# A change to a kernel

A Trainium2 kernel in raw Bass. Each change is traced through the code before it is run; then its result is given, and at the end why.

## The inputs

From the reference program:

~~~python
kernel_name = 'mk_adaln_d1_jaxref_r8_3485e0'
~~~

The reference program's inputs, by name, type and shape:

~~~text
L0_attn_hidden_states: float32 [8, 512, 256]
L0_attn_W_qkvz: float32 [12288, 256]
L0_attn_W_ba: float32 [64, 256]
L0_attn_conv_w: float32 [8192, 1, 4]
L0_attn_dt_bias: float32 [32]
L0_attn_A_log: float32 [32]
L0_attn_norm_weight: float32 [128]
L0_attn_W_out: float32 [256, 4096]
L0_ffn_gate_W: float32 [6, 256]
L0_ffn_W1: float32 [6, 256, 176]
L0_ffn_b1: float32 [6, 176]
L0_ffn_W2: float32 [6, 176, 256]
L0_ffn_b2: float32 [6, 256]
L0_c: float32 [8, 256]
L0_wmod: float32 [256, 1536]
~~~

## The kernel

This version passes the check below. Parts that the changes do not touch are left out, as marked.

~~~python
from contextlib import ExitStack
import numpy as np
import concourse.bass as bass
from concourse import mybir
FP = mybir.dt.float32
BF = mybir.dt.bfloat16
U32 = mybir.dt.uint32
ALU = mybir.AluOpType
ACT = mybir.ActivationFunctionType
AX = mybir.AxisListType
P = 128
B, S, D = 8, 512, 256
KT = D // P
KH, VH, DH = 16, 32, 128
CH = 64
NC = S // CH
NIT = B * KH
E, F = 6, 176
FH = F // 2
TAPS = 4
MODS = 6 * KT
SHIFT_A, SCALE_A, GATE_A, SHIFT_B, SCALE_B, GATE_B = range(0, MODS, KT)
BIG = 1e30
LEVELS = 6
Q_G, Q_BETA, Q_EG, Q_W, Q_GL0, Q_GL1 = range(6)
NQ = 6
# ... lines 27 to 33 stand in the diff
    for n, w in const_columns():
        if n == name:
            return at, w
        at += w
    raise KeyError(name)
CONSTS = sum(w for _, w in const_columns())
def constants():
    r, m = np.arange(P)[:, None], np.arange(P)[None, :]
    f = np.arange(CH)[None, :]
    t = r % CH
# ... lines 44 to 50 stand in the diff
        "mask": np.concatenate(masks, axis=1),
    }
    return np.concatenate([np.asarray(parts[n], np.float32) for n, _ in const_columns()], axis=1)
def over(ap, shape):
    return ap.unsqueeze(2).to_broadcast(shape)
def each(ap, n):
    return ap.unsqueeze(1).to_broadcast([ap.shape[0], n, ap.shape[1]])
def wait(eng, sem, value):
    if not (isinstance(value, int) and value <= 1):
        eng.wait_ge(sem, value)
def modulation_and_gates(nc, io, scratch, const):
    with ExitStack() as ctx:
        def sb(name, shape, dt=FP):
            return ctx.enter_context(nc.sbuf_tensor(name, shape, dt))
# ... lines 65 to 99 left out
        passed = sem("passed1")
# ... lines 101 to 103 left out
        def _(sp):
            for counted in (centred, gates_out, h_out):
                sp.sem_inc(counted, 1)
            sp.dma_start(const["all"], io["consts"]).then_inc(consts_in, 16)
            sp.dma_start(const["norm_w"], io["norm_w"]).then_inc(consts_in, 16)
# ... lines 109 to 113 left out
            with sp.Fori(0, B) as b:
                sp.wait_ge(centred, b + 1)
                sp.sem_inc(passed, 1)
                sp.dma_start(x[:], io["x"][b]).then_inc(x_in, 16)
                sp.wait_ge(h_done, (b + 1) * 2)
                sp.sem_inc(passed, 1)
                sp.dma_start(scratch["h"][b], h[:]).then_inc(h_out, 16)
                sp.wait_ge(row_done, b + 1)
                sp.sem_inc(passed, 1)
# ... lines 123 to 125 left out
                sp.sem_inc(passed, 1)
                sp.wait_ge(beta_done, (b + 1) * 3)
                sp.sem_inc(passed, 1)
# ... lines 129 to 131 left out
                sp.sem_inc(passed, 1)
                sp.wait_ge(gates_out, (b + 1) * 32 + 1)
                sp.sem_inc(passed, 1)
        @block.scalar
        def _(act):
            act.wait_ge(consts_in, 7 * 16)
            act.activation(silu_c[:], cond[:], ACT.Silu).then_inc(silu_done, 1)
            act.activation(rate[:], a_log[:], ACT.Exp).then_inc(rate_done, 1)
            with act.Fori(0, B) as b:
                act.wait_ge(centred, b + 2)
                act.activation(xsq[:], xc[:], ACT.Square).then_inc(squared, 1)
# ... lines 143 to 165 left out
        def _(dve):
            dve.wait_ge(mod_mm, 1)
            mod_v = const["mod"]
            dve.tensor_copy(mod_t[:], p_mod[:, 0:MODS * B].rearrange("p (m b) -> p m b", b=B)).then_inc(mod_done, 1)
            dve.wait_ge(mod_done, 1)
            k = 1
            for at in (SCALE_A, SCALE_B):
                dve.tensor_scalar(mod_t[:, at:at + KT], mod_t[:, at:at + KT], 1.0, None, ALU.add).then_inc(mod_done, 1)
                k += 1
            for at in (GATE_A, GATE_B):
                g = mod_t[:, at:at + KT]
                dve.wait_ge(mod_done, k)
                dve.tensor_scalar(neg[:], g, -1.0, None, ALU.mult).then_inc(mod_done, 1)
# ... lines 179 to 182 left out
                dve.tensor_scalar(g, g, 0.0, 2.0, ALU.is_ge, ALU.mult).then_inc(mod_done, 1)
                k += 1
                dve.wait_ge(mod_done, k)
                dve.tensor_scalar(g, g, -1.0, None, ALU.add).then_inc(mod_done, 1)
                k += 1
                dve.wait_ge(mod_done, k)
                dve.scalar_tensor_tensor(g, neg[:], 0.25, g, ALU.max, ALU.mult).then_inc(mod_done, 1)
# ... lines 190 to 194 left out
            with dve.Fori(0, B) as b:
                dve.wait_ge(mean_mm, b + 1)
                dve.tensor_tensor(xc[:], x[:], each(p_mean[:], KT), ALU.subtract).then_inc(centred, 1)
                dve.tensor_copy(modb[:], mod_v[:, b, :]).then_inc(h_done, 1)
                dve.wait_ge(var_mm, b + 1)
                dve.tensor_scalar(std[:], p_var[:], 1e-5, None, ALU.add).then_inc(var_eps, 1)
                dve.wait_ge(std_done, b + 1)
                dve.reciprocal(std[:], std[:]).then_inc(beta_done, 1)
                dve.wait_ge(beta_done, b * 3 + 1)
                dve.tensor_tensor(xc[:], xc[:], each(std[:], KT), ALU.mult).then_inc(beta_done, 1)
# ... lines 205 to 212 left out
                dve.tensor_tensor(aa[:], raw_a, over(dt_b[:], [P, KH, NC]), ALU.add).then_inc(a_dt, 1)
                dve.wait_ge(exp_a, b + 1)
                dve.tensor_scalar(ea[:], ea[:], 1.0, None, ALU.add).then_inc(ea1, 1)
                dve.wait_ge(exp_b, b + 1)
                dve.tensor_scalar(eb[:], eb[:], 1.0, None, ALU.add).then_inc(graw_done, 1)
                dve.wait_ge(log_a, b + 1)
                dve.scalar_tensor_tensor(aa[:], aa[:], 0.0, ea[:], ALU.max, ALU.add).then_inc(graw_done, 1)
                dve.wait_ge(graw_done, b * 3 + 2)
                dve.scalar_tensor_tensor(graw[:].rearrange("p (k c) -> p k c", c=NC), aa[:], -1.0,
                                         over(rate[:], [P, KH, NC]), ALU.mult, ALU.mult).then_inc(graw_done, 1)
# ... lines 223 to 227 left out
                dve.tensor_tensor(gtail[:], p_g[:, P:2 * P], gcum[:], ALU.subtract).then_inc(gcum_done, 1)
# ... lines 229 to 231 left out
        def _(pe):
# ... lines 233 to 239 left out
            with pe.Fori(0, B) as b:
# ... lines 241 to 262 left out
                pe.transpose(p_t[:, 0:P], gcum[:], const["ident"]).then_inc(row_mm, 1)
def attention(nc, io, scratch, const):
    PK, PQ, PV0, PV1, PZ0, PZ1 = range(6)
    with ExitStack() as ctx:
        def sb(name, shape, dt=FP):
            return ctx.enter_context(nc.sbuf_tensor(name, shape, dt))
# ... lines 269 to 274 left out
        w_in, hid = two("w_in", [P, KT, 6 * P]), two("hid", [P, KT, S])
        w_out, taps = two("w_out", [P, 2, D]), two("taps", [P, 4, TAPS])
        g_row, g_col = two("g_row", [P, NC, CH]), two("g_col", [P, NQ, NC])
        pre = sb("pre", [P, 4, PAD + S])
        conv = sb("conv", [P, 4, S])
        kkq = two("kkq", [P, NC, 3 * CH])
        v_t = sb("v_t", [P, NC, 2, CH])
# ... lines 282 to 294 stand in the diff
        attn = two("attn", [P, NC, P])
        a_full, a_half = sb("a_full", [P, NC, P]), sb("a_half", [P, NC, P], BF)
        k_tok, v_tok = two("k_tok", [P, NC, P]), two("v_tok", [P, NC, P])
# ... lines 298 to 304 stand in the diff
        vw = sb("vw", [P, 2 * DH])
        o_tok, o_nrm = sb("o_tok", [P, NC, DH]), sb("o_nrm", [P, NC, DH])
        o_junk, o_ss, o_sc = sb("o_junk", [P, DH]), sb("o_ss", [P, NC]), sb("o_sc", [P, NC])
        h_t = sb("h_t", [P, 2, S])
        y_acc = sb("y_acc", [P, KT * S])
        p_proj = [pb(f"p_proj{n}", 1) for n in range(2)]
        p_prep = pb("p_prep", 2)
# ... lines 312 to 321 stand in the diff
        fed = [sem("fed0"), sem("fed1")]
        w_fed = [sem("w_fed0"), sem("w_fed1")]
        init, y_zero, y_store = sem("init"), sem("y_zero"), sem("y_store")
        passed = sem("passed")
        FED = 6 * 16
        block = ctx.enter_context(nc.Block())
        class Step:
            def __init__(self, number, parity, round_):
                self.number, self.p, self.round = number, parity, round_
            def at(self, name, k, back=0):
                return (self.number - back) * counts[name] + k + 1
            def wait(self, eng, name, k=None, back=0):
# ... lines 334 to 360 stand in the diff
        def _(sp):
            def feed(j, b, kh, parity):
                for name in ("proj", "pre_done", "tap", "gsm", "dec_in"):
                    wait(sp, s[name], (j - 1) * counts[name] + 1)
                    sp.sem_inc(passed, 1)
                sp.dma_start(w_in[parity][:], io["w_in"][kh]).then_inc(fed[parity], 16)
                sp.dma_start(hid[parity][:], scratch["h"][b]).then_inc(fed[parity], 16)
                sp.dma_start(taps[parity][:], io["taps"][kh]).then_inc(fed[parity], 16)
                sp.dma_start(g_col[parity][:].rearrange("p q c -> p (q c)"), scratch["gates"][b, kh])\
                  .then_inc(fed[parity], 16)
                for hh in range(2):
                    row = scratch["rows"][b, hh, kh, :]
                    sp.dma_start(g_row[parity][hh * CH:(hh + 1) * CH, :, :].rearrange("p c f -> p (c f)"),
                                 row.partition_broadcast(CH)).then_inc(fed[parity], 16)
                wait(sp, s["y_out"], j - 1 + 1)
                sp.sem_inc(passed, 1)
                sp.dma_start(w_out[parity][:], io["w_out"][kh]).then_inc(w_fed[parity], 16)
            feed(0, 0, 0, 0)
            feed(1, 0, 1, 1)
            with sp.Fori(1, KH // 2) as k2:
                feed(k2 * 2, 0, k2 * 2, 0)
                feed(k2 * 2 + 1, 0, k2 * 2 + 1, 1)
            with sp.Fori(1, B) as b:
# ... lines 384 to 392 stand in the diff
            def emit(name, t, n):
                p = t.p
                if name == "P":
                    if n == 0:
                        pe.wait_ge(fed[p], (t.round + 1) * FED)
                    if n < 2:
                        t.wait(pe, "z_done", n + 1, back=1)
                    else:
                        t.wait(pe, "pre_done", n - 1)
                    for kt in range(KT):
                        last = pe.matmul(p_proj[n % 2][:], w_in[p][:, kt, n * P:(n + 1) * P], hid[p][:, kt, :],
                                         start=(kt == 0), stop=(kt == KT - 1))
# ... lines 405 to 431 stand in the diff
                    last.then_inc(s["vt_mm"], 1)
                elif name == "L":
                    t.wait(pe, "a_hf")
                    t.wait(pe, "k_tok_done")
                    for c in range(NC):
                        last = pe.matmul(p_prep[:, c * CH:(c + 1) * CH], a_half[:, c, :], eye_h[:],
                                         start=True, stop=True)
                    last.then_inc(s["q_mm"], 1)
                elif name == "M":
                    t.wait(pe, "y_done", n)
# ... lines 442 to 451 left out
                elif name == "Y":
                    t.wait(pe, "q_done", n + 1)
                    t.wait(pe, "xbd", n)
                    for c in range(NC):
                        last = pe.matmul(p_prep[:, c * CH:(c + 1) * CH], x_bd[:, c, :], q_h[:, c, :],
                                         start=True, stop=True)
                    last.then_inc(s["y_mm"], 1)
                elif name == "E":
                    y = (y0, y1)[n - 1]
                    if n == 1:
# ... lines 462 to 470 stand in the diff
                        t.wait(pe, "xbd", 5)
                        for c in range(NC):
                            last = pe.transpose(p_x[:, c * P:(c + 1) * P], y_bd[:, c, :], ident_h[:])
                        last.then_inc(s["x_mm"], 1)
                elif name == "N":
                    t.wait(pe, "e_done", n)
                    t.wait(pe, "xbd", 6)
                    for c in range(NC):
                        last = pe.matmul(p_prep[:, c * CH:(c + 1) * CH], x_bd[:, c, :], e_h[:, c, :],
                                         start=True, stop=True)
                    last.then_inc(s["n_mm"], 1)
# ... lines 482 to 487 left out
                elif name == "b":
                    if n == 0:
                        t.wait(pe, "inv_done")
                        t.wait(pe, "v_tok_done")
# ... lines 492 to 512 left out
                elif name == "ON":
                    t.wait(pe, "o_nrm_done")
                    t.wait(pe, "v_tok_done", back=-1)
# ... lines 516 to 518 left out
                elif name == "OY":
                    t.wait(pe, "h_done")
                    pe.wait_ge(w_fed[p], (t.round + 1) * 16)
# ... lines 522 to 528 left out
        def _(act):
            act.wait_ge(init, 1)
            def emit(name, t, n):
                p = t.p
                if name == "P" and n < 4:
                    t.wait(act, "proj", n + 1)
                    act.activation(pre[:, n, PAD:], p_proj[n % 2][:], ACT.Copy)
                    act.activation(conv[:, n, :], p_proj[n % 2][:], ACT.Copy, scale=taps[p][:, n, PAD:PAD + 1])\
                       .then_inc(s["pre_done"], 1)
                elif name == "P":
                    t.wait(act, "proj", n + 1)
                    t.wait(act, "h_done", back=2)
                    act.activation(z_t[p][:, n - 4, :], p_proj[n % 2][:], ACT.Silu).then_inc(s["z_done"], 1)
                elif name == "G":
                    t.wait(act, "dec_in", 3)
                    t.wait(act, "attn_done", back=1)
# ... lines 545 to 566 stand in the diff
                    act.activation(mat(k_tok[p]), p_prep[:], ACT.Copy).then_inc(s["k_tok_done"], 1)
                elif name == "VT":
                    t.wait(act, "vt_mm")
                    t.wait(act, "gsm", 7)
                    t.wait(act, "r_done", back=2)
                    t.wait(act, "t_mm", back=2)
                    for c in range(NC):
                        last = act.activation(v_tok[p][:, c, :], p_out[:, c * P:(c + 1) * P], ACT.Copy,
                                              scale=cnk[:, c:c + 1])
                    last.then_inc(s["v_tok_done"], 1)
# ... lines 577 to 580 left out
                elif name == "a" and n > 0:
                    t.wait(act, "s_mm", n)
                    t.wait(act, "o_done", n)
                    for hh in range(2):
                        half = slice(hh * CH, (hh + 1) * CH)
# ... lines 586 to 588 left out
                elif name == "b":
# ... lines 590 to 596 left out
                    act.activation(vx[:], p_b[:, 0:DH], ACT.Copy).then_inc(s["vx_done"], 1)
                elif name == "c":
                    t.wait(act, "o_done", n + 1)
                    act.activation(o_junk[:], o_tok[:, n, :], ACT.Square, accum_out=o_ss[:, n:n + 1])\
                       .then_inc(s["osq"], 1)
            loop(act, emit)
        @block.vector
        def _(dve):
            dve.wait_ge(init, 1)
            eye = const["eye"]
# ... lines 607 to 636 stand in the diff
                        last = dve.tensor_tensor(attn[p][half, :, half], kk[half, :, CH:P], dec_t[half], ALU.mult)
                    last.then_inc(s["attn_done"], 1)
                elif name == "KT":
                    t.wait(dve, "a_bd")
                    t.wait(dve, "q_mm", back=1)
                    for hh in range(2):
                        half = slice(hh * CH, (hh + 1) * CH)
                        last = dve.tensor_copy(a_half[half, :, half], a_full[half, :, half])
                    last.then_inc(s["a_hf"], 1)
                elif name in ("L", "M"):
                    t.wait(dve, "q_mm", n + 1)
                    t.wait(dve, "y_mm", n - 1 if n else 0)
                    dve.tensor_tensor(q_h[:], p_prep[:, 0:512].rearrange("p (c f) -> p c f", f=CH),
                                      each(const["mask"][:, n * CH:(n + 1) * CH], NC), ALU.mult)\
                       .then_inc(s["q_done"], 1)
                    if name == "L":
                        t.wait(dve, "q_done", 1)
                        t.wait(dve, "q_mm", back=1)
                        dve.tensor_tensor(y_h[:], q_h[:], each(eye_h[:], NC), ALU.add).then_inc(s["y_done"], 1)
                        spread(t, 1, y_h)
                elif name == "Y":
# ... lines 658 to 672 stand in the diff
                    dve.tensor_tensor(y1[:], p_prep[:, 0:512].rearrange("p (c f) -> p c f", f=CH), y0[:],
                                      ALU.add).then_inc(s["y1_done"], 1)
                elif name == "N":
                    t.wait(dve, "n_mm", 2)
                    t.wait(dve, "t_mm", back=2)
                    for hh in range(2):
                        half = slice(hh * CH, (hh + 1) * CH)
                        last = dve.tensor_tensor(inv_t[p][half, :, half],
                                                 p_prep[half, 0:512].rearrange("p (c f) -> p c f", f=CH),
                                                 y1[half], ALU.add)
                    last.then_inc(s["inv_done"], 1)
                elif name == "a" and n > 0:
                    t.wait(dve, "s_mm", n)
                    t.wait(dve, "t_mm", n)
                    if n == 1:
                        t.wait(dve, "v_tok_done")
                        t.wait(dve, "gsm")
                    for hh in range(2):
                        half = slice(hh * CH, (hh + 1) * CH)
# ... lines 692 to 695 left out
                elif name == "b" and n < NC - 1:
                    t.wait(dve, "t_mm", n + 1)
                    t.wait(dve, "u_mm", n)
                    dve.tensor_scalar(vw[CH:P, DH:2 * DH], p_b[CH:P, 0:DH], cols[p][CH:P, C_W, n:n + 1], None,
                                      ALU.mult).then_inc(s["vw1"], 1)
                elif name == "c":
                    if n < NC - 1:
                        t.wait(dve, "u_mm", n + 1)
                        if n == 0:
                            dve.tensor_copy(state[1][:], p_a[:, 2 * DH:4 * DH]).then_inc(s["s_done"], 1)
                        else:
                            t.wait(dve, "s_done", n)
                            t.wait(dve, "s_mm", n)
                            for hh in range(2):
                                at = slice(hh * DH, (hh + 1) * DH)
                                last = dve.scalar_tensor_tensor(
                                    state[(n + 1) % 2][:, at], state[n % 2][:, at],
                                    cols[p][:, C_GL0 + hh, n:n + 1], p_a[:, (2 + hh) * DH:(3 + hh) * DH],
                                    ALU.mult, ALU.add)
                            last.then_inc(s["s_done"], 1)
                    t.wait(dve, "o_mm", n + 1)
                    if n == 0:
                        t.wait(dve, "o_nrm_done", back=1)
                        dve.tensor_copy(o_tok[:, 0, :], p_b[:, DH:2 * DH]).then_inc(s["o_done"], 1)
                    else:
# ... lines 721 to 726 stand in the diff
                    t.wait(dve, "y_out", back=1)
                    for hh in range(2):
                        last = dve.scalar_tensor_tensor(
                            h_t[:, hh, :].rearrange("p (c i) -> p c i", i=CH),
                            p_out[:].rearrange("p (c h i) -> p c h i", h=2, i=CH)[:, :, hh, :], const["norm_w"],
                            z_t[p][:, hh, :].rearrange("p (c i) -> p c i", i=CH), ALU.mult, ALU.mult)
                    last.then_inc(s["h_done"], 1)
                elif name == "OY":
                    t.wait(dve, "y_out")
                    t.wait(dve, "y_added", back=1)
                    dve.wait_ge(y_zero, t.sample + 1)
                    dve.tensor_tensor(y_acc[:], p_out[:], y_acc[:], ALU.add).then_inc(s["y_added"], 1)
            def spread(t, n, y):
                t.wait(dve, "y_done", n)
                for hh in range(2):
# ... lines 742 to 755 stand in the diff
                pool.sem_inc(counted, 1)
            for tile in (a_full, attn[0], attn[1], inv_t[0], inv_t[1]):
                pool.memset(tile[:], 0.0)
            for tile in (a_half, y_bd):
                pool.memset(tile[:], 0.0)
# ... lines 761 to 768 stand in the diff
            pool.wait_ge(init, 1)
            def emit(name, t, n):
                p = t.p
                if name == "G":
                    pool.wait_ge(fed[p], (t.round + 1) * FED)
                    pool.tensor_tensor(diff[:], g_row[p][:], over(g_col[p][:, Q_G, :], [P, NC, CH]), ALU.subtract)\
                        .then_inc(s["dec_in"], 1)
                    t.wait(pool, "dec_in", 1)
                    t.wait(pool, "dec", back=1)
                    pool.tensor_tensor(low[:], diff[:], each(const["bound_t"], NC), ALU.add)\
# ... lines 779 to 850 stand in the diff
                        .then_inc(s["o_nrm_done"], 1)
            def after_sample(b):
                pool.wait_ge(s["y_added"], (b + 1) * KH + 1)
                pool.dma_start(scratch["y"][b], y_acc[:]).then_inc(y_store, 16)
                pool.wait_ge(y_store, (b + 1) * 16)
                pool.sem_inc(passed, 1)
                pool.memset(y_acc[:], 0.0).then_inc(y_zero, 1)
            loop(pool, emit, after_sample)
def experts(nc, io, scratch, const):
    with ExitStack() as ctx:
        def sb(name, shape, dt=FP):
            return ctx.enter_context(nc.sbuf_tensor(name, shape, dt))
# ... lines 863 to 876 left out
        b1 = [sb(f"b1_{k}", [FH, 2]) for k in range(2)]
        b2 = [sb(f"b2_{k}", [P, KT]) for k in range(2)]
# ... lines 879 to 891 left out
        passed = sem("passed2")
# ... lines 893 to 895 left out
        def _(sp):
            for counted in (out_done, out_sent):
                sp.sem_inc(counted, 1)
            sp.dma_start(w_gate[:], io["w_gate"]).then_inc(gate_in, 16)
            with sp.Fori(0, B) as b:
                sp.wait_ge(out_done, b * 2 + 1)
                sp.sem_inc(passed, 1)
# ... lines 903 to 905 left out
                sp.sem_inc(passed, 1)
                for k in range(2):
# ... lines 908 to 910 left out
                    sp.dma_start(b1[k][:], io["b1"][e]).then_inc(w_got, 16)
                    sp.dma_start(b2[k][:], io["b2"][e]).then_inc(w_got, 16)
                sp.wait_ge(out_done, (b + 1) * 2 + 1)
                sp.sem_inc(passed, 1)
                sp.dma_start(io["out"][b], out_t[:]).then_inc(out_sent, 16)
            sp.wait_ge(out_sent, B * 16 + 1)
        @block.scalar
        def _(act):
            with act.Fori(0, B) as b:
                act.wait_ge(centred, b + 1)
                act.activation(xsq[:], xc[:], ACT.Square).then_inc(squared, 1)
# ... lines 922 to 932 left out
        def _(dve):
            dve.memset(logit[:], -BIG)
            with dve.Fori(0, B) as b:
                dve.wait_ge(x_in, (b + 1) * 32)
                dve.tensor_copy(modb[:], const["mod"][:, b, :]).then_inc(mod_got, 1)
# ... lines 938 to 943 left out
                dve.tensor_tensor(xc[:], x[:], each(p_mean[:], KT), ALU.subtract).then_inc(centred, 1)
                dve.wait_ge(var_mm, b + 1)
                dve.tensor_scalar(std[:], p_var[:], 1e-5, None, ALU.add).then_inc(var_eps, 1)
                dve.wait_ge(std_done, b + 1)
                dve.reciprocal(std[:], std[:]).then_inc(normed, 1)
                dve.wait_ge(normed, b * 2 + 1)
                dve.tensor_tensor(xc[:], xc[:], each(std[:], KT), ALU.mult).then_inc(normed, 1)
# ... lines 951 to 958 left out
                dve.tensor_scalar(logit[:, 0:E], p_gate[0:1, 0:E], 1.0 / S, None, ALU.mult).then_inc(gstep, 1)
# ... lines 960 to 962 left out
                dve.tensor_scalar(stat[:, 1:2], stat[:, 0:1], -1.0, None, ALU.mult).then_inc(gstep, 1)
                dve.wait_ge(exp_done, b + 1)
                dve.reciprocal(stat[:, 3:4], stat[:, 2:3]).then_inc(gstep, 1)
# ... lines 966 to 1032 left out
def build(nc, io):
# ... lines 1034 to 1039 left out
    with ExitStack() as ctx:
        consts = ctx.enter_context(nc.sbuf_tensor("consts", [P, CONSTS], FP))
        norm_w = ctx.enter_context(nc.sbuf_tensor("norm_w", [P, 1], FP))
        mod = ctx.enter_context(nc.sbuf_tensor("mod", [P, B, MODS], FP))
        const = {"all": consts[:], "norm_w": norm_w[:], "mod": mod}
# ... lines 1045 to 1052 left out
def kernel(L0_attn_hidden_states, L0_attn_W_qkvz, L0_attn_W_ba, L0_attn_conv_w, L0_attn_dt_bias, L0_attn_A_log,
# ... lines 1054 to 1065 left out
    taps = arr(L0_attn_conv_w)[mixed, 0].transpose(0, 2, 1, 3)
# ... lines 1067 to 1069 left out
        return np.repeat(arr(v).reshape(KH, 2).T, CH, axis=0)
# ... lines 1071 to 1092 left out
~~~

## The check

Each version is built for the chip and then run in the instruction-level simulator with its race detector on. The run must end, and the outputs must be finite and agree with the reference within bounds. A version can fail by a data race, a semaphore race, a deadlock, NaN or inf, wrong values, a read of memory that it has not written, or a refusal by the build. The simulator fills memory that was never written with NaN and refuses most reads of bytes that still belong to an earlier tile. The race detector takes semaphore waits and drains, with what follows from them, as order. Queue order serves between TensorE's matmuls and transposes, except in the row-tile case below; on another engine it does not order a compute instruction's write after an earlier compute instruction's read, whatever the distance. It also counts as data races, when nothing orders them, two engines on one PSUM bank and 32-partition quadrant, reads included; two matmuls from different row tiles of one tiling mode into one bank and quadrant; and two Pool instructions in which different Q7 cores both read or both write the same 16 partitions, the cores being counted from each operand's start partition. A wait on an engine's compute instruction covers its earlier compute instructions. Most reads of SBUF or PSUM bytes last written under another tensor's name are refused, padding included.

## Change 1, to the kernel above

~~~diff
--- before.py
+++ after.py
@@ -27,7 +27,7 @@
 C_NCEG, C_EG, C_W, C_GL0, C_GL1, C_S2, C_QS = range(7)
 PAD = TAPS - 1
 def const_columns():
-    return [("ident", P), ("mean", P), ("ones", P), ("tri", P), ("blk", P), ("sel0", P), ("sel1", P),
+    return [("ident", P), ("neg_ident", P), ("mean", P), ("ones", P), ("tri", P), ("blk", P), ("sel0", P), ("sel1", P),
             ("eye", CH), ("bound_t", CH), ("bound_n", CH), ("mask", LEVELS * CH)]
 def const_at(name):
     at = 0
@@ -44,7 +44,7 @@
     same = (r // CH) == (m // CH)
     masks = [((t >> l) % 2 == 0) & ((f >> l) % 2 == 1) & ((t >> (l + 1)) == (f >> (l + 1))) for l in range(LEVELS)]
     parts = {
-        "ident": r == m, "mean": np.full((P, P), 1.0 / D), "ones": np.ones((P, P)),
+        "ident": r == m, "neg_ident": np.where(r == m, -1.0, 0.0), "mean": np.full((P, P), 1.0 / D), "ones": np.ones((P, P)),
         "tri": same & (r <= m), "blk": same, "sel0": np.broadcast_to(r < CH, (P, P)),
         "sel1": np.broadcast_to(r >= CH, (P, P)), "eye": t == f,
         "bound_t": np.where(f >= t, 0.0, -BIG), "bound_n": np.where(f < t, 0.0, BIG),
@@ -282,13 +282,11 @@
         z_t = two("z_t", [P, 2, S])
         kq_sq = sb("kq_sq", [P, NC, 2 * CH])
         norms = sb("norms", [P, 2, NC])
-        inv2 = sb("inv2", [P, 2, NC])
-        inv_q = sb("inv_q", [P, NC])
+        inv = sb("inv", [P, 2, NC])
         cc = sb("cc", [P, NC])
         negc = sb("negc", [P, NC])
         cnk = sb("cnk", [P, NC])
-        exps = sb("exps", [P, 3, 2 * NC])
-        neg_half = sb("neg_half", [P, NC])
+        half_pow, neg_half = sb("half_pow", [P, NC]), sb("neg_half", [P, NC])
         cols = two("cols", [P, 7, NC])
         diff, low, high = (sb(n, [P, NC, CH]) for n in ("diff", "low", "high"))
         dec_t, dec_n, a_dec = (sb(n, [P, NC, CH]) for n in ("dec_t", "dec_n", "a_dec"))
@@ -298,7 +296,7 @@
         eye_h, ident_h = sb("eye_h", [P, CH], BF), sb("ident_h", [P, P], BF)
         q_h, y_h, e_h = (sb(n, [P, NC, CH], BF) for n in ("q_h", "y_h", "e_h"))
         y_bd, x_bd = sb("y_bd", [P, NC, P], BF), sb("x_bd", [P, NC, P], BF)
-        y0, y1, imy = (sb(n, [P, NC, CH]) for n in ("y0", "y1", "imy"))
+        y0, y1 = (sb(n, [P, NC, CH]) for n in ("y0", "y1"))
         inv_t = two("inv_t", [P, NC, P])
         state = two("state", [P, 2 * DH])
         rr, qs_s, vx = (sb(n, [P, DH]) for n in ("rr", "qs_s", "vx"))
@@ -312,10 +310,10 @@
         p_a, p_b = pb("p_a", 1), pb("p_b", 1)
         p_out = pb("p_out", 2)
         p_x = p_prep[:, 512:1024].bitcast(BF)
-        counts = dict(proj=6, pre_done=4, z_done=2, tap=12, kqv=4, sq=1, ss_mm=1, ss_done=1, gsm=11,
-                      dec_in=3, dec=2, kk_mm=1, a_dec_done=1, attn_done=1, a_bd=2, a_hf=1, kt_mm=1, k_tok_done=1,
+        counts = dict(proj=6, pre_done=4, z_done=2, tap=12, kqv=5, sq=1, ss_mm=1, ss_done=1, root=2, gsm=12,
+                      dec_in=3, dec=2, kk_mm=1, a_dec_done=1, attn_done=1, a_bd=1, a_hf=1, kt_mm=1, k_tok_done=1,
                       vt_mm=1, v_tok_done=1, q_mm=6, x_mm=6, y_mm=5, q_done=6, y_done=6, ybd=6, xbd=6,
-                      e_mm=2, n_mm=2, imy_done=2, e_done=2, y1_done=1, inv_done=1,
+                      e_mm=2, n_mm=2, e_done=2, y1_done=1, inv_done=1,
                       s_mm=7, r_done=7, qs_done=7, t_mm=8, vw0=7, vw1=7, vx_done=8, u_mm=7, o_mm=8,
                       s_done=7, o_done=8, osq=8, osm=4, o_nrm_done=1, ot_mm=1, h_done=1, y_out=1, y_added=1)
         s = {n: sem(f"at_{n}") for n in counts}
@@ -334,27 +332,28 @@
                 wait(eng, s[name], self.at(name, counts[name] if k is None else k, back))
         def mat(t):
             return t[:].rearrange("p c f -> p (c f)")
-        SCHEDULE = ("G P0 b0 P1 c0 T0 P2 a1 U0 b1 P3 c1 SQ KK a2 T1 b2 KT c2 U1 L0 a3 VT M1 b3 Y1 c3 P4 M2 a4 b4 Y2 "
-                    "c4 M3 a5 Y3 b5 c5 P5 M4 a6 Y4 b6 c6 M5 a7 Y5 b7 c7 E1 N1 E2 ON N2 OY").split()
-        def run(emit, eng, j, i):
+        SCHEDULE = ("b0 SQ c0 KK a1 b1 SR KT c1 L0 U2 U3 a2 b2 M1 c2 VT Y1 a3 b3 M2 c3 G+ P4 a4 Y2 b4 M3 c4 P5 a5 "
+                    "Y3 b5 M4 P0+ c5 Y4 a6 b6 T0+ M5 c6 P1+ a7 T1+ Y5 b7 T2+ c7 E1 P2+ OS N1 P3+ E2 ON T3+ "
+                    "T4+ OY T5+ U0+ U1+ N2").split()
+        def run(emit, eng, ahead, j, i):
             for name in SCHEDULE:
-                if name[0].islower():
-                    if i is not None:
-                        emit(name[0], i, int(name[1]))
-                elif name in ("ON", "OY"):
-                    if i is not None:
-                        emit(name, i, 0)
-                elif name[1:].isdigit():
-                    emit(name[0], j, int(name[1]))
-                else:
-                    emit(name, j, 0)
+                name, step = (name[:-1], ahead) if name[-1] == "+" else (name, j)
+                if name[0].islower() or name[0] == "O":
+                    step = i
+                if step is not None:
+                    emit(name.rstrip("0123456789"), step, int(name.lstrip("abcEGKLMNOPQRSTUVY") or 0))
+        def start(eng, emit):
+            run(emit, eng, Step(0, 0, 0), None, None)
+            run(emit, eng, Step(1, 1, 0), Step(0, 0, 0), None)
         def loop(eng, emit, after_sample=None):
-            run(emit, eng, Step(0, 0, 0), None)
+            start(eng, emit)
             with eng.Fori(0, B) as b:
                 with eng.Fori(0, KH // 2) as k2:
                     m = b * (KH // 2) + k2
-                    run(emit, eng, Step(m * 2 + 1, 1, m), Step(m * 2, 0, m))
-                    run(emit, eng, Step(m * 2 + 2, 0, m + 1), Step(m * 2 + 1, 1, m))
+                    for u in range(2):
+                        cur = Step(m * 2 + u, u, m)
+                        cur.sample = b
+                        run(emit, eng, Step(m * 2 + 2 + u, u, m + 1), Step(m * 2 + 1 + u, 1 - u, m + u), cur)
                 if after_sample:
                     after_sample(b)
         @block.sync
@@ -384,9 +383,11 @@
                 with sp.Fori(0, KH // 2) as k2:
                     feed(b * KH + k2 * 2, b, k2 * 2, 0)
                     feed(b * KH + k2 * 2 + 1, b, k2 * 2 + 1, 1)
-            feed(NIT, 0, 0, 0)
-            sp.wait_ge(w_fed[0], 16 * (NIT // 2 + 1))
-            sp.wait_ge(fed[0], FED * (NIT // 2 + 1))
+            for parity in range(2):
+                feed(NIT + parity, 0, parity, parity)
+            for parity in range(2):
+                sp.wait_ge(w_fed[parity], 16 * (NIT // 2 + 1))
+                sp.wait_ge(fed[parity], FED * (NIT // 2 + 1))
         @block.tensor
         def _(pe):
             pe.wait_ge(init, 1)
@@ -405,27 +406,27 @@
                     last.then_inc(s["proj"], 1)
                 elif name == "SQ":
                     t.wait(pe, "sq")
-                    t.wait(pe, "inv_done", back=1)
-                    for c in range(NC):
-                        last = pe.matmul(p_prep[:, c:c + 1], kq_sq[:, c, :], const["ones"][:, 0:1],
+                    t.wait(pe, "y_added", back=2)
+                    for c in range(NC):
+                        last = pe.matmul(p_out[:, c:c + 1], kq_sq[:, c, :], const["ones"][:, 0:1],
                                          start=True, stop=True)
                     last.then_inc(s["ss_mm"], 1)
                 elif name == "KK":
-                    t.wait(pe, "kqv", 2)
-                    t.wait(pe, "ss_done")
+                    t.wait(pe, "kqv", 3)
+                    t.wait(pe, "inv_done", back=1)
                     for c in range(NC):
                         last = pe.matmul(p_prep[:, c * P:(c + 1) * P], kkq[p][:, c, 0:P], kkq[p][:, c, CH:3 * CH],
                                          start=True, stop=True)
                     last.then_inc(s["kk_mm"], 1)
                 elif name == "KT":
                     t.wait(pe, "attn_done")
-                    t.wait(pe, "a_dec_done")
+                    t.wait(pe, "a_bd")
                     for c in range(NC):
                         last = pe.transpose(p_prep[:, c * P:(c + 1) * P], kkq[p][:, c, 0:P], const["ident"])
                     last.then_inc(s["kt_mm"], 1)
                 elif name == "VT":
-                    t.wait(pe, "kqv", 4)
-                    t.wait(pe, "y_added", back=2)
+                    t.wait(pe, "kqv", 5)
+                    t.wait(pe, "ss_done")
                     for c in range(NC):
                         last = pe.transpose(p_out[:, c * P:(c + 1) * P], v_t[:, c].rearrange("p h i -> p (h i)"),
                                             const["ident"])
@@ -462,9 +463,11 @@
                         t.wait(pe, "y_done", 6)
                     else:
                         t.wait(pe, "y1_done")
+                    pe.matmul(p_prep[:, 0:NC * CH], const["neg_ident"], y[:].rearrange("p c f -> p (c f)"),
+                              start=True, stop=False)
                     for c in range(NC):
                         last = pe.matmul(p_prep[:, c * CH:(c + 1) * CH], a_full[:, c, :], y[:, c, :],
-                                         start=True, stop=True)
+                                         start=False, stop=(c == NC - 1))
                     last.then_inc(s["e_mm"], 1)
                     if n == 1:
                         t.wait(pe, "ybd", 6)
@@ -545,22 +548,23 @@
                     t.wait(act, "a_dec_done", back=1)
                     act.activation(dec_t[:], low[:], ACT.Exp).then_inc(s["dec"], 1)
                     act.activation(dec_n[:], high[:], ACT.Exp, scale=-1.0).then_inc(s["dec"], 1)
-                elif name == "U" and n == 0:
-                    t.wait(act, "tap", 5)
+                elif name == "U" and n < 2:
+                    t.wait(act, "tap", 5 + n)
                     t.wait(act, "s_mm", back=2)
-                    for r in range(2):
-                        last = act.activation(kkq[p][:, :, r * CH:(r + 1) * CH],
-                                              conv[:, 0, :].rearrange("p (c i) -> p c i", i=CH), ACT.Silu)
-                    last.then_inc(s["kqv"], 1)
-                    t.wait(act, "tap", 6)
-                    act.activation(kkq[p][:, :, 2 * CH:3 * CH], conv[:, 1, :].rearrange("p (c i) -> p c i", i=CH),
-                                   ACT.Silu).then_inc(s["kqv"], 1)
+                    act.activation(kkq[p][:, :, (n + 1) * CH:(n + 2) * CH],
+                                   conv[:, n, :].rearrange("p (c i) -> p c i", i=CH), ACT.Silu)\
+                       .then_inc(s["kqv"], 1)
+                elif name == "SQ":
+                    t.wait(act, "kqv", 2)
+                    t.wait(act, "ss_mm", back=1)
+                    act.activation(kq_sq[:], kkq[p][:, :, CH:3 * CH], ACT.Square).then_inc(s["sq"], 1)
+                    act.activation(kkq[p][:, :, 0:CH], conv[:, 0, :].rearrange("p (c i) -> p c i", i=CH), ACT.Silu)\
+                       .then_inc(s["kqv"], 1)
                 elif name == "U":
                     t.wait(act, "vt_mm", back=1)
-                    for hh in range(2):
-                        t.wait(act, "tap", 11 + hh)
-                        act.activation(v_t[:, :, hh, :], conv[:, 2 + hh, :].rearrange("p (c i) -> p c i", i=CH),
-                                       ACT.Silu).then_inc(s["kqv"], 1)
+                    t.wait(act, "tap", 9 + n)
+                    act.activation(v_t[:, :, n - 2, :], conv[:, n, :].rearrange("p (c i) -> p c i", i=CH), ACT.Silu)\
+                       .then_inc(s["kqv"], 1)
                 elif name == "KT":
                     t.wait(act, "kt_mm")
                     t.wait(act, "u_mm", back=2)
@@ -607,30 +611,63 @@
             def emit(name, t, n):
                 p = t.p
                 if name == "T":
-                    for k in range(PAD):
-                        for u in range(2):
-                            tile = 2 * n + u
-                            if k == 0:
-                                t.wait(dve, "pre_done", tile + 1)
-                            else:
-                                t.wait(dve, "tap", 6 * n + 2 * (k - 1) + u + 1)
-                            dve.scalar_tensor_tensor(conv[:, tile, :], pre[:, tile, k:k + S],
-                                                     taps[p][:, tile, k:k + 1], conv[:, tile, :],
-                                                     ALU.mult, ALU.add).then_inc(s["tap"], 1)
+                    k = n % PAD
+                    for u in range(2):
+                        tile = 2 * (n // PAD) + u
+                        if k == 0:
+                            t.wait(dve, "pre_done", tile + 1)
+                        else:
+                            t.wait(dve, "tap", 2 * (n - 1) + u + 1)
+                        dve.scalar_tensor_tensor(conv[:, tile, :], pre[:, tile, k:k + S],
+                                                 taps[p][:, tile, k:k + 1], conv[:, tile, :],
+                                                 ALU.mult, ALU.add).then_inc(s["tap"], 1)
                 elif name == "SQ":
+                    out = cols[p]
+                    g = g_col[p]
+                    dve.tensor_copy(out[:, C_EG:C_GL1 + 1, :], g[:, Q_EG:Q_GL1 + 1, :]).then_inc(s["gsm"], 1)
                     t.wait(dve, "ss_mm")
-                    t.wait(dve, "gsm", back=1)
                     for kq in range(2):
                         for hh in range(2):
                             last = dve.tensor_copy(norms[hh * CH:(hh + 1) * CH, kq, :],
-                                                   p_prep[kq * CH:(kq + 1) * CH, 0:NC])
+                                                   p_out[kq * CH:(kq + 1) * CH, 0:NC])
                     last.then_inc(s["ss_done"], 1)
+                    n_k, inv_k = norms[:, 0, :], inv[:, 0, :]
+                    t.wait(dve, "root", 1)
+                    dve.tensor_scalar(n_k, n_k, 1e-6, None, ALU.add).then_inc(s["gsm"], 1)
+                    t.wait(dve, "gsm", 2)
+                    dve.reciprocal(inv_k, n_k).then_inc(s["gsm"], 1)
+                    t.wait(dve, "gsm", 3)
+                    t.wait(dve, "v_tok_done", back=1)
+                    t.wait(dve, "a_dec_done", back=1)
+                    dve.tensor_tensor(cc[:], inv_k, g[:, Q_BETA, :], ALU.mult).then_inc(s["gsm"], 1)
+                    t.wait(dve, "gsm", 4)
+                    dve.tensor_tensor(cc[:], inv_k, cc[:], ALU.mult).then_inc(s["gsm"], 1)
+                    t.wait(dve, "gsm", 5)
+                    dve.tensor_scalar(negc[:], cc[:], -1.0, None, ALU.mult).then_inc(s["gsm"], 1)
+                    dve.tensor_tensor(cnk[:], cc[:], n_k, ALU.mult).then_inc(s["gsm"], 1)
+                    t.wait(dve, "gsm", 6)
+                    dve.tensor_tensor(out[:, C_NCEG, :], negc[:], g[:, Q_EG, :], ALU.mult).then_inc(s["gsm"], 1)
+                elif name == "SR":
+                    n_q, inv_q = norms[:, 1, :], inv[:, 1, :]
+                    t.wait(dve, "root", 2)
+                    dve.tensor_scalar(n_q, n_q, 1e-6, None, ALU.add).then_inc(s["gsm"], 1)
+                    t.wait(dve, "gsm", 9)
+                    dve.reciprocal(inv_q, n_q).then_inc(s["gsm"], 1)
+                    t.wait(dve, "gsm", 10)
+                    dve.scalar_tensor_tensor(cols[p][:, C_S2, :], inv_q, 1.0 / (DH * DH), inv_q, ALU.mult, ALU.mult)\
+                       .then_inc(s["gsm"], 1)
+                    dve.tensor_scalar(cols[p][:, C_QS, :], inv_q, float(DH) ** -0.5, None, ALU.mult)\
+                       .then_inc(s["gsm"], 1)
                 elif name == "KK":
                     kk = p_prep[:].rearrange("p (c f) -> p c f", f=P)
                     t.wait(dve, "kk_mm")
-                    t.wait(dve, "dec", 2)
-                    t.wait(dve, "a_bd", back=1)
-                    dve.tensor_tensor(a_dec[:], kk[:, :, 0:CH], dec_n[:], ALU.mult).then_inc(s["a_dec_done"], 1)
+                    t.wait(dve, "a_dec_done")
+                    t.wait(dve, "e_mm", back=1)
+                    for hh in range(2):
+                        half = slice(hh * CH, (hh + 1) * CH)
+                        last = dve.tensor_tensor(a_full[half, :, half], kk[half, :, 0:CH], a_dec[half], ALU.mult)
+                    last.then_inc(s["a_bd"], 1)
+                    t.wait(dve, "dec", 1)
                     t.wait(dve, "o_mm", back=2)
                     for hh in range(2):
                         half = slice(hh * CH, (hh + 1) * CH)
@@ -658,15 +695,14 @@
                     t.wait(dve, "y_mm", n)
                     y_new = y_h if n < LEVELS - 1 else y0
                     if n == LEVELS - 1:
-                        t.wait(dve, "imy_done", back=1)
                         t.wait(dve, "e_mm", back=1)
                     dve.tensor_tensor(y_new[:], p_prep[:, 0:512].rearrange("p (c f) -> p c f", f=CH), y_h[:],
                                       ALU.add).then_inc(s["y_done"], 1)
                     spread(t, n + 1, y_new)
                 elif name == "E":
                     t.wait(dve, "e_mm", n)
-                    t.wait(dve, "imy_done", n)
-                    dve.tensor_tensor(e_h[:], p_prep[:, 0:512].rearrange("p (c f) -> p c f", f=CH), imy[:],
+                    t.wait(dve, "n_mm", n - 1)
+                    dve.tensor_tensor(e_h[:], p_prep[:, 0:512].rearrange("p (c f) -> p c f", f=CH), each(eye, NC),
                                       ALU.add).then_inc(s["e_done"], 1)
                 elif name == "N" and n == 1:
                     t.wait(dve, "n_mm", 1)
@@ -721,6 +757,14 @@
                         t.wait(dve, "qs_done", n)
                         dve.tensor_tensor(o_tok[:, n, :], p_b[:, DH:2 * DH], qs_s[:], ALU.add)\
                            .then_inc(s["o_done"], 1)
+                elif name == "OS":
+                    t.wait(dve, "osq")
+                    t.wait(dve, "o_nrm_done", back=1)
+                    dve.tensor_tensor(o_sc[:], o_ss[:], cols[p][:, C_S2, :], ALU.mult).then_inc(s["osm"], 1)
+                    t.wait(dve, "osm", 1)
+                    dve.tensor_scalar(o_sc[:], o_sc[:], 1e-6, None, ALU.add).then_inc(s["osm"], 1)
+                    t.wait(dve, "osm", 3)
+                    dve.tensor_tensor(o_sc[:], o_sc[:], cols[p][:, C_QS, :], ALU.mult).then_inc(s["osm"], 1)
                 elif name == "ON":
                     t.wait(dve, "ot_mm")
                     t.wait(dve, "z_done")
@@ -742,14 +786,7 @@
                     half = slice(hh * CH, (hh + 1) * CH)
                     last = dve.tensor_copy(y_bd[half, :, half], y[half])
                 last.then_inc(s["ybd"], 1)
-            run(emit, dve, Step(0, 0, 0), None)
-            with dve.Fori(0, B) as b:
-                with dve.Fori(0, KH // 2) as k2:
-                    m = b * (KH // 2) + k2
-                    for u in range(2):
-                        cur = Step(m * 2 + u, u, m)
-                        cur.sample = b
-                        run(emit, dve, Step(m * 2 + 1 + u, 1 - u, m + u), cur)
+            loop(dve, emit)
         @block.gpsimd
         def _(pool):
             for counted in s.values():
@@ -761,8 +798,7 @@
             pool.memset(vw[:], 0.0)
             pool.memset(pre[:], 0.0)
             pool.memset(y_acc[:], 0.0).then_inc(y_zero, 1)
-            for n, v in enumerate((0.5, -2.0, -1.0)):
-                pool.memset(exps[:, n, :], v)
+            pool.memset(half_pow[:], 0.5)
             pool.memset(neg_half[:], -0.5)
             pool.tensor_copy(eye_h[:], const["eye"])
             pool.tensor_copy(ident_h[:], const["ident"]).then_inc(init, 1)
@@ -779,72 +815,23 @@
                         .then_inc(s["dec_in"], 1)
                     pool.tensor_tensor(high[:], diff[:], each(const["bound_n"], NC), ALU.add)\
                         .then_inc(s["dec_in"], 1)
+                elif name == "SR":
+                    t.wait(pool, "ss_done")
+                    pool.sem_inc(passed, 1)
+                    pool.tensor_tensor(norms[:, 1, :], norms[:, 1, :], half_pow[:], ALU.pow).then_inc(s["root"], 1)
                 elif name == "SQ":
-                    t.wait(pool, "kqv", 2)
-                    t.wait(pool, "ss_mm", back=1)
-                    pool.tensor_tensor(kq_sq[:], kkq[p][:, :, CH:3 * CH], kkq[p][:, :, CH:3 * CH], ALU.mult)\
-                        .then_inc(s["sq"], 1)
-                    out = cols[p]
-                    g = g_col[p]
-                    t.wait(pool, "y_added", back=2)
+                    t.wait(pool, "ss_done")
                     pool.sem_inc(passed, 1)
-                    pool.tensor_copy(out[:, C_EG:C_GL1 + 1, :], g[:, Q_EG:Q_GL1 + 1, :]).then_inc(s["gsm"], 1)
-                    t.wait(pool, "ss_done")
-                    n16 = norms[:].rearrange("p a c -> p (a c)")
-                    pool.tensor_tensor(n16, n16, exps[:, 0, :], ALU.pow).then_inc(s["gsm"], 1)
-                    t.wait(pool, "gsm", 2)
+                    pool.tensor_tensor(norms[:, 0, :], norms[:, 0, :], half_pow[:], ALU.pow).then_inc(s["root"], 1)
+                    t.wait(pool, "gsm", 6)
+                    t.wait(pool, "dec", 2)
+                    t.wait(pool, "a_bd", back=1)
+                    pool.tensor_tensor(a_dec[:], dec_n[:], over(negc[:], [P, NC, CH]), ALU.mult)\
+                        .then_inc(s["a_dec_done"], 1)
+                elif name == "OS":
+                    t.wait(pool, "osm", 2)
                     pool.sem_inc(passed, 1)
-                    pool.tensor_scalar(n16, n16, 1e-6, None, ALU.add).then_inc(s["gsm"], 1)
-                    t.wait(pool, "gsm", 3)
-                    pool.tensor_tensor(inv2[:].rearrange("p a c -> p (a c)"), n16, exps[:, 1, :], ALU.pow)\
-                        .then_inc(s["gsm"], 1)
-                    t.wait(pool, "gsm", 4)
-                    t.wait(pool, "v_tok_done", back=1)
-                    pool.tensor_tensor(cc[:], inv2[:, 0, :], g[:, Q_BETA, :], ALU.mult).then_inc(s["gsm"], 1)
-                    t.wait(pool, "gsm", 5)
-                    pool.sem_inc(passed, 1)
-                    pool.tensor_scalar(negc[:], cc[:], -1.0, None, ALU.mult).then_inc(s["gsm"], 1)
-                    pool.tensor_tensor(cnk[:], cc[:], norms[:, 0, :], ALU.mult).then_inc(s["gsm"], 1)
-                    t.wait(pool, "gsm", 6)
-                    pool.tensor_tensor(out[:, C_NCEG, :], negc[:], g[:, Q_EG, :], ALU.mult).then_inc(s["gsm"], 1)
-                    pool.tensor_scalar(out[:, C_S2, :], inv2[:, 1, :], 1.0 / (DH * DH), None, ALU.mult)\
-                        .then_inc(s["gsm"], 1)
-                    pool.tensor_tensor(inv_q[:], norms[:, 1, :], exps[:, 2, 0:NC], ALU.pow).then_inc(s["gsm"], 1)
-                    t.wait(pool, "gsm", 10)
-                    pool.sem_inc(passed, 1)
-                    pool.tensor_scalar(out[:, C_QS, :], inv_q[:], float(DH) ** -0.5, None, ALU.mult)\
-                        .then_inc(s["gsm"], 1)
-                elif name == "KK":
-                    t.wait(pool, "a_dec_done")
-                    t.wait(pool, "e_mm", back=1)
-                    t.wait(pool, "gsm")
-                    for hh in range(2):
-                        half = slice(hh * CH, (hh + 1) * CH)
-                        if hh:
-                            t.wait(pool, "a_bd", 1)
-                        pool.tensor_tensor(a_full[half, :, half], a_dec[half],
-                                           over(negc[half], [CH, NC, CH]), ALU.mult).then_inc(s["a_bd"], 1)
-                elif name == "Y" and n == LEVELS - 1 or name == "N" and n == 1:
-                    y, k = (y0, 1) if name == "Y" else (y1, 2)
-                    if k == 1:
-                        t.wait(pool, "a_bd")
-                        t.wait(pool, "y_done", LEVELS)
-                        t.wait(pool, "e_done", back=1)
-                    else:
-                        t.wait(pool, "y1_done")
-                        t.wait(pool, "e_done", 1)
-                    pool.tensor_tensor(imy[:], each(const["eye"], NC), y[:], ALU.subtract)\
-                        .then_inc(s["imy_done"], 1)
-                elif name == "ON":
-                    t.wait(pool, "osq")
-                    pool.tensor_tensor(o_sc[:], o_ss[:], cols[p][:, C_S2, :], ALU.mult).then_inc(s["osm"], 1)
-                    t.wait(pool, "osm", 1)
-                    pool.sem_inc(passed, 1)
-                    pool.tensor_scalar(o_sc[:], o_sc[:], 1e-6, None, ALU.add).then_inc(s["osm"], 1)
-                    t.wait(pool, "osm", 2)
                     pool.tensor_tensor(o_sc[:], o_sc[:], neg_half[:], ALU.pow).then_inc(s["osm"], 1)
-                    t.wait(pool, "osm", 3)
-                    pool.tensor_tensor(o_sc[:], o_sc[:], cols[p][:, C_QS, :], ALU.mult).then_inc(s["osm"], 1)
                     t.wait(pool, "osm", 4)
                     t.wait(pool, "ot_mm", back=1)
                     pool.tensor_tensor(o_nrm[:], o_tok[:], over(o_sc[:], [P, NC, DH]), ALU.mult)\
~~~

### Trace

1. The hunks in order.
 - Constants: adds `neg_ident`, 128 columns.
 - Tiles: `inv2`, `inv_q`, `exps` and `imy` go; `inv` and `half_pow` come.
 - `counts`: `kqv` 5, `root` 2, `gsm` 12, `a_bd` 1; `imy_done` is gone.
 - `SCHEDULE`, `run`, `start`, `loop`: three steps per pass (`ahead`, `j`, `i`).
 - SP tail: feeds for NIT and NIT+1.
 - PE: SQ writes `p_out`; KK, KT, VT waits; E adds a `neg_ident` matmul in `p_prep`.
 - ACT: U split by tile; SQ squares into `kq_sq`.
 - DVE: T split into T0..T5; SQ and SR do the `gsm` chain; KK writes `a_full`; E adds `eye`; OS does `osm`; it uses the common `loop`.
 - Pool: keeps the pow operations with 0.5 and -0.5 and `o_nrm`, and takes over `a_dec` from DVE.

2. Space and name parsing. `neg_ident` adds 512 bytes per partition, while `imy` alone returned 8*64*4 = 2048, so there is no growth. `name.lstrip("abcEGKLMNOPQRSTUVY")` leaves "" for "SR", "OS", "VT" and "KK", and the digit for "P1". Every name resolves.

3. `gsm` count. SQ gives copy 1, add 2, reciprocal 3, `cc` 4, `cc` 5, `negc` 6, `cnk` 7, NCEG 8. SR gives 9, 10, 11, 12. The total is 12, matching `counts`. The waits 2, 3, 4, 5, 6, 9 and 10 each name the producer. ACT's VT waits `gsm` 7, which is `cnk`. `osm` goes 1, 2 on DVE, 3 on Pool, 4 on DVE, and the waits match.

4. Does the DVE copy from `g_col[p]` read before the DMA lands? DVE ran T of that step first: it waits `pre_done`, ACT waited `proj`, and PE waited `pe.wait_ge(fed[p], (t.round + 1) * FED)`. The chain closes this read. For the write to `cols[p]`, the readers of step j-2 precede its `o_mm` and `o_nrm_done`, which lead to `y_out`, waited for by DVE in OY one pass earlier.

5. `norms`: the dropped `t.wait(dve, "gsm", back=1)` protected against reads of the previous step. DVE itself waited `gsm` 10 in the previous SR, after both its reads of `n_k` and the reciprocal of `n_q`; the pow writes are covered by `root` 1 and 2. Ordered.

6. `p_out`: SQ waits `y_added` back=2, VT waits `ss_done`, and ON waits `v_tok_done` of the next step. With OY, which waits `h_done`, the four uses alternate with waits. `p_prep`: KK waits `inv_done` back=1, which is the last DVE read of bank 0 for step j-1.

7. E: `neg_ident` with `start=True` over 512 fp32 columns is one whole 2 KiB bank, and the eight later matmuls accumulate with `start=False`. The Trainium skill's PSUM page says a matmul without the first flag adds where the bits are set, and the first matmul set them on all 512 columns. The result is A y - y, then plus `eye`: the former sum `A y + (I - y)`.

8. Tap counts: T0 gives 1, 2; T1 gives 3, 4; T2 gives 5, 6; T3..T5 give 7..12. U0 waits 5, U1 waits 6, U2 waits 11, U3 waits 12. These are the final values per tile. For `conv` being rewritten by ACT in P0+, PE's P0 waits `z_done` 1 back=1, an ACT instruction later than SQ, U2 and U3 of that step, so the write is ordered.

9. Where T sits relative to P in the schedule. The order is `Y3 b5 M4 P0+ c5 Y4 a6 b6 T0+ M5 c6 P1+ a7 T1+`. T0 covers two tiles: `for u in range(2)`, `tile = 2 * (n // PAD) + u`, and for k = 0 `t.wait(dve, "pre_done", tile + 1)`. So T0+ needs `pre_done` 1 and also 2. `pre_done` 2 is incremented by ACT in P with n = 1, which is P1+, two slots after M5 and one after c6. Can ACT reach P1+ while DVE stands at T0+?

10. First start run, `Step(0,0,0), None, None`: only the ahead entries run. ACT does P0, P1; DVE T0 waits `pre_done` 2 (value 3), which arrives. No cycle.

11. Second start run, `Step(1,1,0), Step(0,0,0), None`: `i` is None, so a, b, c and O entries are skipped. PE between P0+ and P1+ has Y4 and M5 of step 0. M5's visible wait is `y_done` 5, from DVE's Y4, ahead of T0+. ACT has no c6 here. On the printed lines the second pass also gets through.

12. First loop trip, m = 0, u = 0: ahead is step 2, j is step 1, i is step 0. On ACT the order is P0+, c5, ..., c6, P1+. ACT's c6 reads
 `t.wait(act, "o_done", n + 1)`
 with n = 6, number 0: value 0*8 + 7 + 1 = 8.
 `o_done` starts at 1 (`pool.sem_inc(counted, 1)`) and is incremented only in DVE's c, once per n. After c0..c5 it stands at 7. The eighth comes from DVE's c6.

13. On DVE the order is c5, Y4, a6, b6, T0+, M5, c6. T0+ for step 2, tile 1, waits `pre_done` at 2*4 + 2 + 1 = 11. Steps 0 and 1 gave 8 increments, so with the initial 1 the value is 9, and P0+ makes it 10. The eleventh is ACT's P1+, queued after its c6.

14. Could either pass the other? DVE issues T0+'s wait before its c6, and ACT issues c6's wait before P1+. These are `wait_ge` instructions in each engine's own in-order stream, and the Trainium skill's PSUM page calls the ScalarE and VectorE queues strict FIFO. No other engine increments `pre_done` or `o_done`: Pool's only touch is the single initial increment. The omitted lines on PE cannot supply either count.

15. The cycle is therefore: DVE T0+ needs ACT P1+; ACT P1+ is behind ACT c6; ACT c6 needs DVE c6; DVE c6 is behind DVE T0+. It closes in the first loop trip on every schedule. The former order had `P1 c0 T0`, with T0 after P1, so that wait was met.

16. The other T entries: T1+ and T2+ need T0's taps only; T3+ needs `pre_done` 3 and 4, and P2+ and P3+ stand before it. Only T0+ precedes its producer.

17. SP tail: steps 0, 2, ..., NIT give NIT/2 + 1 rounds on `fed[0]`, and 1, ..., NIT+1 the same on `fed[1]`. Both match the final waits. Pool: SQ's `gsm` 6 wait is met by DVE after `root` 1, which Pool increments before it, so there is no second cycle.

18. Weighing: the data-order and value checks closed. The one fault is the circular wait of step 15, which needs no timing luck and is met before any output of the attention part is stored. The forecast is that ACT stops waiting for `o_done` 8 and DVE for `pre_done` 11, and the run does not end.

Verdict before the run: it deadlocks (chance of passing: 2 in 100).

### Result

The version deadlocked.

~~~text
DeadlockException: Deadlock detected!
simulate(): machine quiescent with 8 timeline(s) still parked — deadlock:
  Core 0: ACT waits for DVE, DVE waits for ACT.
  The program has branches, so an instruction said to be still to come may never run.
  Core 0: ACT is stuck at I-2329 (Activation, kernel.py:604): at_o_done (Sem173) is 7 and must be >= 8. DVE I-2824 (TensorCopy, kernel.py:755) adds 1 on each pass of its loop, and DVE is stuck in that loop at I-3049; 15 more instructions would add to it.
  Core 0: DVE is stuck at I-3049 (TensorScalarPtr, kernel.py:621): at_pre_done (Sem131) is 10 and must be >= 11. ACT I-2309 (Activation, kernel.py:539) adds 1 on each pass of its loop, and ACT is stuck in that loop at I-2329; 7 more instructions would add to it.
  Core 0: SP is stuck at I-445 (EventSemaphore, just before kernel.py:376): at_y_out (Sem179) is 1 and must be >= 2. PE I-1508 (Matmult, kernel.py:527) would add 1, but comes 73 instructions after I-1412, where PE is stuck; 1 more instruction would add to it.
  Core 0: PL is stuck at I-3677 (EventSemaphore, just before kernel.py:834): at_osm (Sem175) is 1 and must be >= 3. DVE I-3107 (TensorTensor, kernel.py:763) would add 1, but comes 32 instructions after I-3049, where DVE is stuck; 7 more instructions would add to it.
  Core 0: PE is stuck at I-1412 (EventSemaphore, just before kernel.py:489): at_s_done (Sem172) is 7 and must be >= 8. DVE I-2821 (TensorCopy, kernel.p
~~~

## Trying a fix

Steps 12 to 15 found this fault. The message gives `at_o_done` 7 of 8 to ACT and `at_pre_done` 10 of 11 to DVE, the counts of steps 12 and 13. The PE line is cut. A repair must put `T0+` behind `P1+`; moving `T0+` alone reorders only DVE.

~~~diff
--- before.py
+++ after.py
@@ -334,5 +334,5 @@
             return t[:].rearrange("p c f -> p (c f)")
         SCHEDULE = ("b0 SQ c0 KK a1 b1 SR KT c1 L0 U2 U3 a2 b2 M1 c2 VT Y1 a3 b3 M2 c3 G+ P4 a4 Y2 b4 M3 c4 P5 a5 "
-                    "Y3 b5 M4 P0+ c5 Y4 a6 b6 T0+ M5 c6 P1+ a7 T1+ Y5 b7 T2+ c7 E1 P2+ OS N1 P3+ E2 ON T3+ "
+                    "Y3 b5 M4 P0+ c5 Y4 a6 b6 M5 c6 P1+ T0+ a7 T1+ Y5 b7 T2+ c7 E1 P2+ OS N1 P3+ E2 ON T3+ "
                     "T4+ OY T5+ U0+ U1+ N2").split()
         def run(emit, eng, ahead, j, i):
~~~

DVE now issues c6 first, which brings `o_done` to 8. ACT then passes c6 and runs P1+, and `pre_done` reaches 11 before DVE needs it. T0 still precedes T1, so the tap counts stay, and T3+ still follows P3+. No tile or count changes. The risk is a fault in the later passes that the deadlock hid, such as a race around OS, ON or the sample change; the printed waits there appear to close. Chance of passing: 91 in 100.

The patched version passed the check.

The run confirms that both waits are met and that no fault hidden by the deadlock fails this check in the later passes; the patched version was not run on a chip. It does not matter whether `pre_done` reaches 11 before DVE arrives at `T0+`: DVE waits there, and the `o_done` increment that ACT needs on the way to P1+ is no longer behind that wait. The patch cures the fault by order alone, with no wait added. It gives up T0's place ahead of M5 and c6 on DVE and keeps the rest of the change. That a repair must put `T0+` behind `P1+` is too strong: by the printed waits, `P1+` ahead of c6, even if still behind `T0+`, would also open the cycle, since ACT would reach it without `o_done` 8. That order is untested here.

## Why change 1 failed

The rule comes from the code: a wait can be met only by an increment that does not itself come behind that wait, in its own queue or through the waits of other engines. Before the change, the order `P0 b0 P1 c0 T0` kept both P entries ahead of T0, whose first taps read two tiles. A chip would hang too (not run), as the Trainium skill's PSUM page calls the ScalarE and VectorE queues strict FIFO.

The trace in hindsight. The forecast was right. Step 9 raised the question by setting T0's two-tile wait against the place of P1+, and steps 12 to 15 decided it. The run bears out the conclusion of steps 10 and 11: both start passes get through, since the counters already hold the increments of steps 0 and 1. Two steps are false in a detail. Step 2 finds no growth, but it counts `attention` alone: `imy` was a tile of that function, while `consts` is allocated in `build`, so 512 bytes more per partition are held beside the tiles of the other two functions. The patched version builds, so they fit. Step 16 says that T1+ and T2+ need T0's taps only, but for n = 2 the wait `2 * (n - 1) + u + 1` names taps 3 and 4, which T1 gives; its conclusion that only T0+ precedes its producer stands. Step 11 leaned on visible lines only for PE's M5; the message shows PE parked later, on `s_done`. The failing run does not reach the SP tail of step 17; the patched version carries it unchanged and passes.

To carry over. When a software-pipelined schedule shared by several engines is reordered, list for each entry every count it waits for, all tiles included, and check that each producer entry stands earlier in the list, or that nothing which must run before the producer waits, directly or through other engines, for what the stalled engine issues behind that wait.
